# Five row places for the shared-expert tiles, with expert weight loads moved to the ACT queue and the shared low part moved to Pool

A Trainium2 kernel in raw Bass, reviewed for correctness before it was run.

## The reference

~~~python
import numpy as np
import jax
import jax.numpy as jnp
def _softmax(x, axis=-1):
    return jax.nn.softmax(x, axis=axis)
def _gelu(x):
    return jax.nn.gelu(x, approximate=True)
def _silu(x):
    return jax.nn.silu(x)
def _sigmoid(x):
    return jax.nn.sigmoid(x)
def _layernorm(x, axis=-1, eps=1e-05):
    m = jnp.mean(x, axis=axis, keepdims=True)
    v = jnp.var(x, axis=axis, keepdims=True)
    return (x - m) / jnp.sqrt(v + eps)
def _scatter_add(tgt, idx, src, axis=0):
    return tgt.at[idx].add(src)
def _segment_sum(src, seg, n):
    return jax.ops.segment_sum(src, seg, n)
kernel_name = 'mk_seq_postln_d1_jaxref_r4_386a6e'
def setup_inputs(seed: int=0):
    np.random.seed(seed)
    _w = jnp.asarray
    def _L0_attn_setup():
        import jax, jax.numpy as jnp
        import numpy as np
        B, N, D = (2, 1024, 512)
        H, DH, W = (8, 128, 128)
        SCALE = 8.0
        def _l2norm(t):
            return t / jnp.maximum(jnp.linalg.norm(t, axis=-1, keepdims=True), 1e-12)
        key = jax.random.key(seed)
        ks = jax.random.split(key, 5)
        return {'x': jax.random.normal(ks[0], (B, N, D), jnp.float32), 'Wq': jax.random.normal(ks[1], (H * DH, D), jnp.float32) * 0.02, 'Wkv': jax.random.normal(ks[2], (2 * H * DH, D), jnp.float32) * 0.02, 'q_scale': jnp.ones((DH,), jnp.float32), 'k_scale': jnp.ones((DH,), jnp.float32), 'Wg': jax.random.normal(ks[3], (H, D), jnp.float32) * 0.02, 'bg': jnp.zeros((H,), jnp.float32), 'Wo': jax.random.normal(ks[4], (D, H * DH), jnp.float32) * 0.02}
    _L0_attn_in = _L0_attn_setup()
    def _L0_ffn_setup():
        import jax, jax.numpy as jnp
        import numpy as np
        B, S, DIM = (2, 512, 512)
        INTER = 256
        E = 8
        K = 2
        N_SHARED = 1
        ROUTE_SCALE = 1.0
        key = jax.random.key(seed)
        ks = jax.random.split(key, 8)
        s_in = 1.0 / np.sqrt(DIM)
        s_hid = 1.0 / np.sqrt(INTER)
        return {'x': jax.random.normal(ks[0], (B, S, DIM), dtype=jnp.float32), 'gate_w': jax.random.normal(ks[1], (E, DIM), dtype=jnp.float32) * s_in, 'w1': jax.random.normal(ks[2], (E, INTER, DIM), dtype=jnp.float32) * s_in, 'w2': jax.random.normal(ks[3], (E, DIM, INTER), dtype=jnp.float32) * s_hid, 'w3': jax.random.normal(ks[4], (E, INTER, DIM), dtype=jnp.float32) * s_in, 'ws1': jax.random.normal(ks[5], (N_SHARED * INTER, DIM), dtype=jnp.float32) * s_in, 'ws2': jax.random.normal(ks[6], (DIM, N_SHARED * INTER), dtype=jnp.float32) * s_hid, 'ws3': jax.random.normal(ks[7], (N_SHARED * INTER, DIM), dtype=jnp.float32) * s_in}
    _L0_ffn_in = _L0_ffn_setup()
    _d = {'L0_attn_x': _L0_attn_in['x'], 'L0_attn_Wq': _L0_attn_in['Wq'], 'L0_attn_Wkv': _L0_attn_in['Wkv'], 'L0_attn_q_scale': _L0_attn_in['q_scale'], 'L0_attn_k_scale': _L0_attn_in['k_scale'], 'L0_attn_Wg': _L0_attn_in['Wg'], 'L0_attn_bg': _L0_attn_in['bg'], 'L0_attn_Wo': _L0_attn_in['Wo'], 'L0_ffn_gate_w': _L0_ffn_in['gate_w'], 'L0_ffn_w1': _L0_ffn_in['w1'], 'L0_ffn_w2': _L0_ffn_in['w2'], 'L0_ffn_w3': _L0_ffn_in['w3'], 'L0_ffn_ws1': _L0_ffn_in['ws1'], 'L0_ffn_ws2': _L0_ffn_in['ws2'], 'L0_ffn_ws3': _L0_ffn_in['ws3']}
    _x0 = _d['L0_attn_x']
    _d['L0_attn_x'] = jax.random.normal(jax.random.fold_in(jax.random.key(seed), 1), (4, 1024, 512), dtype=_x0.dtype)
    del _x0
    return _d
def reference(L0_attn_x, L0_attn_Wq, L0_attn_Wkv, L0_attn_q_scale, L0_attn_k_scale, L0_attn_Wg, L0_attn_bg, L0_attn_Wo, L0_ffn_gate_w, L0_ffn_w1, L0_ffn_w2, L0_ffn_w3, L0_ffn_ws1, L0_ffn_ws2, L0_ffn_ws3):
    def _L0_attn_ref(x, Wq, Wkv, q_scale, k_scale, Wg, bg, Wo):
        import jax, jax.numpy as jnp
        import numpy as np
        B, N, D = (2, 1024, 512)
        H, DH, W = (8, 128, 128)
        SCALE = 8.0
        def _l2norm(t):
            return t / jnp.maximum(jnp.linalg.norm(t, axis=-1, keepdims=True), 1e-12)
        b, n, _ = x.shape
        inner = H * DH
        q = (x @ Wq.T).reshape(b, n, H, DH).transpose(0, 2, 1, 3)
        kv = x @ Wkv.T
        k = kv[..., :inner].reshape(b, n, H, DH).transpose(0, 2, 1, 3)
        v = kv[..., inner:].reshape(b, n, H, DH).transpose(0, 2, 1, 3)
        q = _l2norm(q) * q_scale
        k = _l2norm(k) * k_scale
        nb = n // W
        qb = q.reshape(b, H, nb, W, DH)
        kb = k.reshape(b, H, nb, W, DH)
        vb = v.reshape(b, H, nb, W, DH)
        def look_around(t):
            prev = jnp.concatenate([jnp.zeros_like(t[:, :, :1]), t[:, :, :-1]], axis=2)
            return jnp.concatenate([prev, t], axis=3)
        kw, vw = (look_around(kb), look_around(vb))
        pos = jnp.arange(n).reshape(nb, W)
        pos_prev = jnp.concatenate([jnp.full((1, W), -1), pos[:-1]], axis=0)
        posk = jnp.concatenate([pos_prev, pos], axis=1)
        dist = pos[:, :, None] - posk[:, None, :]
        mask = (posk[:, None, :] >= 0) & (dist >= 0) & (dist <= W)
        sim = jnp.einsum('bhnid,bhnjd->bhnij', qb * SCALE, kw)
        sim = jnp.where(mask, sim, jnp.finfo(sim.dtype).min)
        attn = jax.nn.softmax(sim, axis=-1)
        o = jnp.einsum('bhnij,bhnjd->bhnid', attn, vw).reshape(b, H, n, DH)
        gates = jax.nn.sigmoid(jnp.einsum('bnd,hd->bhn', x, Wg) + bg[None, :, None])
        o = o * gates[..., None]
        o = o.transpose(0, 2, 1, 3).reshape(b, n, inner)
        return o @ Wo.T
    def _L0_ffn_ref(x, gate_w, w1, w2, w3, ws1, ws2, ws3):
        import jax, jax.numpy as jnp
        import numpy as np
        B, S, DIM = (2, 512, 512)
        INTER = 256
        E = 8
        K = 2
        N_SHARED = 1
        ROUTE_SCALE = 1.0
        shape = x.shape
        xf = x.reshape(-1, DIM)
        scores = jax.nn.softmax(xf @ gate_w.T, axis=-1)
        weights, idx = jax.lax.top_k(scores, K)
        weights = weights * ROUTE_SCALE
        h = jnp.einsum('td,eid->eti', xf, w1)
        g = jax.nn.silu(h) * jnp.einsum('td,eid->eti', xf, w3)
        eo = jnp.einsum('eti,edi->etd', g, w2)
        comb = jnp.einsum('tke,tk->te', jax.nn.one_hot(idx, E, dtype=xf.dtype), weights)
        y = jnp.einsum('etd,te->td', eo, comb)
        z = jax.nn.silu(xf @ ws1.T) * (xf @ ws3.T) @ ws2.T
        return (y + z).reshape(shape)
    x = L0_attn_x
    x = _layernorm(x + _L0_attn_ref(x, L0_attn_Wq, L0_attn_Wkv, L0_attn_q_scale, L0_attn_k_scale, L0_attn_Wg, L0_attn_bg, L0_attn_Wo), axis=-1)
    x = _layernorm(x + _L0_ffn_ref(x, L0_ffn_gate_w, L0_ffn_w1, L0_ffn_w2, L0_ffn_w3, L0_ffn_ws1, L0_ffn_ws2, L0_ffn_ws3), axis=-1)
    return x
_drawn_inputs = setup_inputs
def setup_inputs(seed=0):
    import zlib
    import numpy as np
    out = dict(_drawn_inputs(seed))
    spreads = {'L0_attn_q_scale': (1.0, 0.6), 'L0_attn_k_scale': (1.0, 0.6), 'L0_attn_bg': (0.0, 0.8)}
    factors = {'L0_attn_Wq': 2.705, 'L0_attn_Wg': 5.837}
    for name, (base, spread) in spreads.items():
        noise = np.random.default_rng([zlib.crc32(name.encode()), seed]).standard_normal(out[name].shape)
        drawn = base * np.exp(spread * noise) if base else spread * noise
        out[name] = jnp.asarray(drawn.astype(out[name].dtype))
    for name, factor in factors.items():
        out[name] = (out[name] * factor).astype(out[name].dtype)
    return out
~~~

## The kernel before

This version passed the check below.

Parts that the change does not touch are left out, as marked.

~~~python
from contextlib import ExitStack
import concourse.bass as bass
from concourse import mybir
ALU = mybir.AluOpType
ACT = mybir.ActivationFunctionType
F32 = mybir.dt.float32
F32R = mybir.dt.float32r
BF16 = mybir.dt.bfloat16
U32 = mybir.dt.uint32
I32 = mybir.dt.int32
AX_X = mybir.AxisListType.X
P = 128
D = 512
DC = D // P
H = 8
T = 4096
NT = T // P
BLOCKS = 8
E = 8
I = 256
IC = I // P
EPS = 1e-5
BIG = 1e38
GRP = 512
HPG = GRP // P
NX = (2 * T + E * (P - 1)) // P
NX += NX % 2
S1 = 12
G = 2
NG = NT // G
SLOTS = E * T + NX * P
NQ = NX + NT
NCOL = 3 * H * P + H + E
DG = D + E
NSC = 2 * NT
RS = 24
def block_kernel(nc, x, xT, wqkvT, woT, wo, wgT, bg, qs, ks, gateT, w13T, w2T, out):
    x2_d = nc.dram_tensor("x2_d", [T, D], F32, kind="Internal").ap()
    slot_d = nc.dram_tensor("slot_d", [SLOTS, 2], F32, kind="Internal").ap()
    eo_d = nc.dram_tensor("eo_d", [2 * T + NX * P, D], F32, kind="Internal").ap()
    z_d = nc.dram_tensor("z_d", [T, D], F32, kind="Internal").ap()
    with ExitStack() as ctx:
        def sem(name):
            return ctx.enter_context(nc.semaphore(name))
        def sbuf(stack, name, shape, dt=F32):
            return stack.enter_context(nc.sbuf_tensor(name, shape, dt))
        bank = [ctx.enter_context(nc.psum_tensor(f"bank{i}", [P, GRP], F32)) for i in range(8)]
# ... lines 48 to 159 left out
        idx_u = sbuf(sb, "idx_u", [P, NX], U32)
        dst_u = sbuf(sb, "dst_u", [P, NX], U32)
        slot_f = sbuf(sb, "slot_f", [P, 2, NX])
        slot_w = sbuf(sb, "slot_w", [P, NX])
        expert_of = sbuf(sb, "expert_of", [P, NX], I32)
        ones_e = sbuf(sb, "ones_e", [P, E])
        jp = sbuf(sb, "jp", [P, E])
        small = sbuf(sb, "small", [P, 6, E])
        small_i = sbuf(sb, "small_i", [P, 2, E], I32)
        blk_f = sbuf(sb, "blk_f", [P, E])
        blk_u = sbuf(sb, "blk_u", [P, E], U32)
        idxc = sbuf(sb, "idxc", [P, E, 1], U32)
        dstc = sbuf(sb, "dstc", [P, E, 1], U32)
        sbuf(sb, "to_the_shared_low_part", [P, 3 * H * P // 2 - NX * (E + 7) - 14 * E])
        sh13l = sbuf(sb, "sh13l", [P, DC, GRP], F32R)
        sb.close()
        wg_in = sem("wg_in")
        small_in = sem("small_in")
        consts = sem("consts")
        kv_clear = sem("kv_clear")
        ident0 = sem("ident0")
        w_in = [sem(f"w_in{i}") for i in range(6)]
        w_hi = sem("w_hi")
        w_lo = sem("w_lo")
        wg_split = sem("wg_split")
        qks_s = sem("qks_s")
        xt_in = [sem(f"xt_in{i}") for i in range(2)]
        xr_in = [sem(f"xr_in{i}") for i in range(2)]
        x_hi = sem("x_hi")
        x_lo = sem("x_lo")
        proj = sem("proj")
# ... lines 191 to 234 left out
        tok_zero = sem("tok_zero")
        route_const = sem("route_const")
        b_const = sem("b_const")
        blk_s = sem("blk_s")
        experts_s = sem("experts_s")
        scat = sem("scat")
        tok_in = sem("tok_in")
        sh_in = sem("sh_in")
        tok_turned = sem("tok_turned")
        idx_s = sem("idx_s")
        w13_in = [sem(f"w13_in{i}") for i in range(E)]
        f_hi = sem("f_hi")
        f_lo = sem("f_lo")
        sh2_in = sem("sh2_in")
        w2_in = sem("w2_in")
        bx_in = [sem(f"bx_in{i}") for i in range(4)]
        bxg_in = [sem(f"bxg_in{i}") for i in range(4)]
        idxc_s = sem("idxc_s")
        dstc_s = sem("dstc_s")
        tx_s = sem("tx_s")
        bx_hi = sem("bx_hi")
        bx_lo = sem("bx_lo")
        h_s = sem("h_s")
        sil_s = sem("sil_s")
        g_s = sem("g_s")
        tg_s = sem("tg_s")
        gt_s = sem("gt_s")
        eo_s = sem("eo_s")
        res_s2 = sem("res_s2")
        wres_s = sem("wres_s")
        eo_out = [sem(f"eo_out{i}") for i in range(2)]
# ... lines 266 to 279 left out
        PROJ = ["q0", "k0", "q1", "k1", "v0", "v1", "v2"]
        QKV_COLS = {"q0": 0, "k0": H * P, "q1": GRP, "k1": H * P + GRP, "v0": 2 * H * P, "v1": 2 * H * P + GRP,
                    "v2": 2 * H * P + GRP + GRP // 2}
        QKV_WIDTH = {"v1": GRP // 2, "v2": GRP // 2 + H + E}
        PROJ_QK = ["q0", "k0", "q1", "k1"]
        W_LOADS = ["q0", "k0", "q1", "k1", "v0", "v1"]
        def projected(s, name):
            return 7 * s + PROJ.index(name) + 1
        NW = 8
# ... lines 289 to 295 left out
            return 2 + RS * g + k
        def settled(eng):
            eng.sem_inc(turns[eng.engine], 1)
        def stages(s, middle):
            return (middle or s < NT), (middle or 1 <= s <= NT), (middle or s >= 2)
        def kind(q):
            return None if q < 0 or q >= NQ else "ex" if S1 <= q < S1 + NX else "sh"
        def row(q, q0):
            return q - S1 if kind(q0) == "ex" else q if q0 < S1 else q - NX
        def interior(q):
            return S1 + 4 <= q < S1 + NX - 4
        def taken(q, q0):
            return (res_s2 if kind(q0) == "sh" else wres_s), row(q, q0) + 1
        def stored(q, q0):
            return (eo_out if kind(q0) == "sh" else exo_out)[q0 % 2], 8 * (row(q, q0) - q0 % 2) + 16
        def landed(q, q0):
            return (bxg_in if kind(q0) == "ex" else bx_in)[q0 % 4], 4 * (row(q, q0) - q0 % 4) + 16
        def tile_steps(eng, step):
            for q in range(3, S1 + 4):
                step(q, q)
            with eng.Fori((S1 + 4) // 4, (S1 + NX - 4) // 4) as i:
                for k in range(4):
                    step(4 * i + k, S1 + 4 + k)
            for q in range(S1 + NX - 4, NQ + 1):
                step(q, q)
        PAIRS = NT // 2
        FIRST = S1 + NX
        SLOT_Q = S1 - 3
        EARLY = S1 // 2
        ORDER = [6, 0, 7, 1, 8, 9, 2, 10, 3, 11, 4, 12, 5, 13, 14, 15]
        AT = [3, 4, 5, 6, 7, 8, 10, 11, 12, 13, 14, 15, 16, 17, 18, 20]
        assert sorted(ORDER) == list(range(PAIRS))
        assert all(c < EARLY or at >= 2 * c + 2 - S1 for c, at in zip(ORDER, AT))
        AFTER = range(PAIRS, PAIRS + 2)
# ... lines 330 to 337 left out
        def _(sp):
            sp.dma_start(xt[:, 0, :, :], xT[:, 0:P].rearrange("(c p) n -> p c n", p=P)).then_inc(xt_in[0], 16)
            for n in range(NW):
                if n >= 6:
                    sp.wait_ge(w_lo, n - 5)
                if n < 6:
                    c0 = [0, H * P, GRP, H * P + GRP, 2 * H * P, 2 * H * P + GRP][n]
                    src = wqkvT[:, c0:c0 + GRP].rearrange("(c p) n -> p c n", p=P)
                else:
                    src = woT[(n - 6) * HPG * P:(n - 5) * HPG * P, :].rearrange("(c p) n -> p c n", p=P)
                sp.dma_start(stage[n % 6], src).then_inc(w_in[n % 6], 16)
            def weights(e):
                src = w13T[e, :, :].rearrange("(c p) n -> p c n", p=P)
                sp.dma_start(w13_f[e][:, :, :], src).then_inc(w13_in[e], 16)
            def load(q, q0):
                sp.dma_start(bx[:, q0 % 4, :], x2_d[bass.ds(row(q, q0) * P, P), :]).then_inc(bx_in[q0 % 4], 16)
            def store_rows(w, par):
                sp.wait_ge(x2_s, w + 1)
                settled(sp)
                sp.dma_start(x2_d[bass.ds(w * P, P), :], xr[:, par, 0:D]).then_inc(x2_out[par], 16)
            def step(s, j, middle=False, group=None):
                par = j % 2
                proj_on, attn_on, out_on = stages(s, middle)
                if middle or s + 1 < NT:
                    if middle or s >= 1:
                        sp.wait_ge(x_lo, s)
                        settled(sp)
                    sp.dma_start(xt[:, 1 - par, :, :],
                                 xT[:, bass.ds((s + 1) * P, P)].rearrange("(c p) n -> p c n", p=P))\
                      .then_inc(xt_in[1 - par], 16)
                if out_on:
                    store_rows(s - 2, par)
                if middle or s >= 2:
                    sp.wait_ge(x2_out[par], 16 * (s // 2) if not middle else 8 * (s - par))
                    settled(sp)
                sp.dma_start(xr[:, par, 0:D], x[bass.ds(s * P, P), :]).then_inc(xr_in[par], 16)
                if not middle and s == 0:
                    sp.dma_start(wo_n[:, :, :], wo.rearrange("(c p) k -> p c k", p=P)).then_inc(wo_n_in, 16)
                if not middle and s == 2:
                    sp.wait_ge(wog_s, 1)
                    sp.dma_start(sh_raw[:, :, :], w13T[E, :, :].rearrange("(c p) n -> p c n", p=P)).then_inc(sh_in, 16)
            in_steps(sp, step)
            sp.wait_ge(proj, 7 * NT)
            sp.wait_ge(x_lo, NT + 1)
            sp.wait_ge(ss_s, 4 * NT)
            for q in range(3):
                load(q, q)
            weights(0)
            weights(1)
            store_rows(NT - 2, 0)
            sp.wait_ge(sim_s, 4 * NT)
            sp.dma_start(sh2[:, :, :], w2T[E, :, :].rearrange("(c p) n -> p c n", p=P)).then_inc(sh2_in, 16)
            load(3, 3)
            weights(2)
            weights(3)
            store_rows(NT - 1, 1)
            sp.wait_ge(wo_s, 2 * NT)
            weights(4)
            def load_pair(n):
                b, c = n % 4, ORDER[n]
                if n >= 4:
                    sp.wait_ge(o_s, 2 * (n - 4) + 2)
                for dst, src in ((ga, eo_d), (gb, eo_d[T:2 * T, :])):
                    sp.dma_start(dst[:, b, :, :],
                                 src[c * 2 * P:(c + 1) * 2 * P, :].rearrange("(t p) n -> p t n", p=P))\
                      .then_inc(g_in[b], 16)
                if c < EARLY:
                    sp.dma_start(zl[:, b, :, :], z_d[c * 2 * P:(c + 1) * 2 * P, :].rearrange("(t p) n -> p t n", p=P))\
                      .then_inc(z_in[b], 16)
            def store_pair(n):
                c = ORDER[n]
                for k in range(2):
                    sp.wait_ge(o_s, 2 * n + k + 1)
                    sp.dma_start(out[(2 * c + k) * P:(2 * c + k + 1) * P, :], oo[:, n % 2, k, :]).then_inc(o_out[n % 2], 16)
            def combine(n):
                if 2 <= n:
                    store_pair(n - 2)
                if n + 2 < PAIRS:
                    load_pair(n + 2)
            def step(q, q0):
                par = q0 % 2
                if q0 == 3:
                    sp.wait_ge(res_s2, 1)
                    load(4, 4)
                if kind(q0 + 2) == "sh":
                    if kind(q0 - 2) == "sh":
                        sp.wait_ge(res_s2, row(q - 2, q0 - 2) + 1)
                    else:
                        sp.wait_ge(tx_s, q - 1)
                    load(q + 2, q0 + 2)
                if q0 in (3, 4, 5):
                    weights(q0 + 2)
                if 3 <= q0 < 3 + E:
                    e = q0 - 3
                    sp.dma_start(w2e[:, e, :, :], w2T[e, :, :].rearrange("(c p) n -> p c n", p=P)).then_inc(w2_in, 16)
                if 1 <= q0 <= S1:
                    for k in ((0, 1, 2) if q0 == 3 else (q0 - 1,)):
                        sp.wait_ge(*taken(k, k))
                        sp.dma_start(z_d[k * P:(k + 1) * P, :], eo[:, k % 2, :]).then_inc(eo_out[k % 2], 16)
                if q0 == FIRST + 2:
                    for i in range(2):
                        sp.wait_ge(exo_out[i], 16 * NX // 2)
                        sp.wait_ge(eo_out[i], 16 * S1 // 2)
                    sp.wait_ge(h_s, FIRST)
                    load_pair(0)
                    load_pair(1)
                if pair_at(q0) is not None:
                    combine(pair_at(q0))
            tile_steps(sp, step)
            for n in AFTER:
# ... lines 448 to 451 left out
        def _(pool):
# ... lines 453 to 464 left out
            split_x(0, 0, first=True)
            pool.memset(ident[:, :], 0.0).then_inc(ident0, 1)
            pool.memset(nhalf[:, :], -0.5).then_inc(consts, 1)
            pool.memset(mask[:, :, :], 0.0).then_inc(ident0, 1)
# ... lines 469 to 494 left out
            def table_constants():
                pool.wait_ge(wo_s, 2 * NT)
                pool.iota(jx[:, :, :], pattern=[[1, NX], [0, E]], base=0, channel_multiplier=0,
                          allow_small_or_imprecise_dtypes=True).then_inc(b_const, 1)
# ... lines 499 to 514 left out
            def next_ids(g):
                pool.wait_ge(scat, 32 * G * (g + 1))
                settled(pool)
                pool.tensor_scalar(rec[:, :, :, 0], rec[:, :, :, 0], float(G * P), None, ALU.add).then_inc(rec_id, 1)
            def power(n, first=False):
                pool.wait_ge(ssmax_s, n + 1)
# ... lines 521 to 541 left out
                power(4 * s + 2)
                if attn_on:
                    normalise(s - 1, 1)
                power(4 * s + 3)
                if middle or s + 1 < NT:
                    split_x(s + 1, 1 - par, first=(not middle and s == 0))
                if not middle and s == 1:
                    group_constants()
                if j == 0 and middle:
                    next_ids(group - 1)
                if j == 1 and group is not None:
                    if not middle:
                        pool.wait_ge(tok_zero, 16)
                    scatter_records(group, range(G))
            in_steps(pool, step)
            row_power(NT - 2)
            normalise(NT - 1, 0)
            normalise(NT - 1, 1)
            next_ids(NG - 3)
            row_power(NT - 1)
            def weight_low(e):
                pool.wait_ge(f_hi, e + 2)
                pool.tensor_tensor(w13l[:, e, :, :], w13_f[e][:, :, :], w13h[:, e, :, :].bitcast(F32),
                                   ALU.subtract).then_inc(f_lo, 1)
            table_constants()
            scatter_records(NG - 2, range(G))
            weight_low(0)
            next_ids(NG - 2)
            scatter_records(NG - 1, range(G))
            pool.wait_ge(blk_s, 1)
            pool.wait_ge(scat, 16 * NSC)
            pool.indirect_dma_start(out=slot_t[0:NX, :], out_offset=None, in_=slot_d.rearrange("(r c) a -> r (c a)", c=P),
                                    in_offset=bass.IndirectOffsetOnAxis(blk_u[0:NX, 0:1], 0)).then_inc(tok_in, 16)
            def gather(q, q0):
                b = q0 % 4
                pool.wait_ge(tx_s, q - 3)
                settled(pool)
                if S1 <= q0 < S1 + 4:
                    pool.wait_ge(res_s2, q0 - 3)
                pool.tensor_copy(idxc[:, b, :], idx_u[:, bass.ds(row(q, q0), 1)]).then_inc(idxc_s, 1)
                pool.wait_ge(idxc_s, row(q, q0) + 1)
                settled(pool)
                pool.indirect_dma_start(out=bx[:, b, :], out_offset=None, in_=x2_d,
                                        in_offset=bass.IndirectOffsetOnAxis(idxc[:, b, :], 0)).then_inc(bxg_in[b], 16)
            def scatter_results(q, q0):
                par = q0 % 2
                if q0 >= S1 + 2:
                    pool.wait_ge(*stored(q - 2, q0 - 2))
                    settled(pool)
                pool.tensor_copy(dstc[:, par, :], dst_u[:, bass.ds(row(q, q0), 1)]).then_inc(dstc_s, 1)
                pool.wait_ge(*taken(q, q0))
                settled(pool)
                pool.wait_ge(dstc_s, row(q, q0) + 1)
                settled(pool)
                pool.indirect_dma_start(out=eo_d, out_offset=bass.IndirectOffsetOnAxis(dstc[:, par, :], 0),
                                        in_=eo[:, par, :], in_offset=None).then_inc(exo_out[par], 16)
            def add_pair(n):
                b = n % 4
                pool.wait_ge(g_in[b], 32 * (n // 4) + 32)
                pool.tensor_tensor(ga[:, b, :, :], ga[:, b, :, :], gb[:, b, :, :], ALU.add).then_inc(gab_s, 1)
            def pair_power(n):
                pool.wait_ge(fve, n + 1)
# ... lines 604 to 626 left out
        def _(act):
# ... lines 628 to 632 left out
            def weight_high(n):
# ... lines 634 to 637 left out
                else:
                    act.wait_ge(w_lo, 6)
                    dst = woh[:, (n - 6) * HPG:(n - 5) * HPG, 0:D]
                act.activation(dst, stage[n % 6], ACT.Copy).then_inc(w_hi, 1)
            weight_high(0)
            act.wait_ge(wg_in, 32)
# ... lines 644 to 647 left out
            def weight_hi(e):
                act.wait_ge(w13_in[e], 16)
                act.activation(w13h[:, e, :, :], w13_f[e][:, :, :], ACT.Copy).then_inc(f_hi, 1)
            def split_b(q, q0):
                par = q0 % 2
                act.wait_ge(tx_s, q + 1)
                if q0 >= 2:
                    act.wait_ge(h_s, q - 1)
                act.activation(bh[:, par, :, :], bank[par][:, :], ACT.Copy).then_inc(bx_hi, 1)
            def squares(s, j, n, first=False):
                act.wait_ge(proj, projected(s, PROJ_QK[j]))
# ... lines 659 to 683 left out
            def o_high(u, g, first):
                act.wait_ge(pv_s, 2 * u + g + 1)
                if not first:
                    act.wait_ge(wo_s, 2 * u)
                act.activation(oh[:, g * HPG:(g + 1) * HPG, :], psO[:, :], ACT.Copy).then_inc(o_hi, 1)
            def v_copy(s, g, par, wait):
# ... lines 690 to 751 left out
            def turned(q, q0):
                par = q0 % 2
                act.wait_ge(tg_s, q + 1)
                if q0 >= 2:
                    act.wait_ge(eo_s, q - 1)
                act.activation(gT[:, par, :, :], bank[4 + par][:, 0:I], ACT.Copy).then_inc(gt_s, 1)
            def silu(q, q0):
                par = q0 % 2
                act.wait_ge(h_s, q + 1)
                if q0 >= 2:
                    act.wait_ge(tg_s, q - 1)
                act.activation(gg[:, par, :], bank[2 + par][:, 0:I], ACT.Silu).then_inc(sil_s, 1)
            act.wait_ge(sh_in, 16)
            act.wait_ge(proj, 7 * NT)
            act.wait_ge(x_lo, NT + 1)
            act.activation(sh13h[:, :, :], sh_raw[:, :, :], ACT.Copy).then_inc(f_hi, 1)
            u = NT - 1
            heads_T(u, 0, u % 2, True)
# ... lines 770 to 798 left out
                    normalise(n - 1)
            def step(q, q0):
                par = q0 % 2
                if q0 + 1 < NQ:
                    split_b(q + 1, q0 + 1)
                turned(q - 1, q0 - 1)
                if q0 < NQ:
                    silu(q, q0)
                if kind(q0 - 1) == "ex":
                    act.wait_ge(eo_s, q)
                    act.wait_ge(*stored(q - 3, q0 - 3))
                    act.activation(eo[:, 1 - par, :], bank[6 + 1 - par][:, :], ACT.Copy,
                                   scale=slot_w[:, bass.ds(row(q - 1, q0 - 1), 1)]).then_inc(wres_s, 1)
                if 3 <= q0 < 3 + E - 1:
                    weight_hi(q0 - 2)
                if pair_at(q0) is not None:
                    combine(pair_at(q0))
            tile_steps(act, step)
            for n in AFTER:
                combine(n)
        @block.tensor
        def _(pe):
            def turn_tokens(q, q0):
                par = q0 % 2
                pe.wait_ge(*landed(q, q0))
                if q0 >= 2:
                    pe.wait_ge(bx_lo, q - 1)
                for c in range(DC):
                    mm = pe.transpose(bank[par][:, c * P:(c + 1) * P], bx[:, q0 % 4, c * P:(c + 1) * P], ident[:, :])
                mm.then_inc(tx_s, 1)
            def expert_at(j):
                settled(pe)
                return nc.values_load(expert_of[0:1, bass.ds(j, 1)], engines=[mybir.EngineType.PE], min_val=0,
                                      max_val=E - 1, skip_runtime_bounds_check_because="it is a count cut off at E - 1")
            def hidden(q, q0):
                par = q0 % 2
                pe.wait_ge(bx_lo, q + 1)
                if q0 >= 2:
                    pe.wait_ge(g_s, q - 1)
                if q0 == 0:
                    pe.wait_ge(f_lo, 1)
                if q0 == S1:
                    pe.wait_ge(f_lo, E + 1)
                    pe.wait_ge(experts_s, 1)
                if kind(q0) == "ex":
# ... lines 844 to 847 left out
                for c in range(DC):
                    for k, (a, b) in enumerate(((bh, hi), (bh, lo), (bl, hi))):
                        mm = pe.matmul(bank[2 + par][:, :], a[:, par, c, :], b[:, c, :], start=(c == 0 and k == 0),
                                       stop=(c == DC - 1 and k == 2))
                mm.then_inc(h_s, 1)
            def turn_g(q, q0):
                par = q0 % 2
# ... lines 855 to 857 left out
                for m in range(IC):
                    mm = pe.transpose(bank[4 + par][:, m * P:(m + 1) * P], gg[:, par, m * P:(m + 1) * P], ident[:, :])
                mm.then_inc(tg_s, 1)
            def expert_out(q, q0):
                par = q0 % 2
# ... lines 863 to 867 left out
                if q0 == S1:
                    pe.wait_ge(w2_in, 16 * E)
                if kind(q0) == "ex":
                    w2 = w2e[:, bass.ds(expert_at(row(q, q0)), 1), :, :].rearrange("p a c n -> p (a c) n")
                else:
                    w2 = sh2[:, :, :]
                for m in range(IC):
                    mm = pe.matmul(bank[6 + par][:, :], gT[:, par, m, :], w2[:, m, :], start=(m == 0), stop=(m == IC - 1))
                mm.then_inc(eo_s, 1)
            def count_choices(g, out):
                pe.wait_ge(route_const, 6)
# ... lines 879 to 883 left out
                for t in range(G):
                    mm = pe.matmul(out[:, G * E:G * E + E], ones[:, :], both_e[:, t, :], start=(t == 0), stop=(t == G - 1))
                mm.then_inc(counts, 1)
            def project(s, name, par, first, s_out=False, group=None):
                b = psY if name == "v2" else psA[0 if name in ("q0", "q1", "v0") else 1]
# ... lines 889 to 912 left out
                for c in range(DC):
                    for k, (a, wt) in enumerate(((xh, wh), (xh, wl), (xl, wh))):
                        mm = pe.matmul(b[:, 0:n], a[:, par, c, :], wt[:, c, cols], start=(c == 0 and k == 0),
                                       stop=(c == DC - 1 and k == 2))
                mm.then_inc(proj, 1)
            def sum_gate():
                pe.wait_ge(ident0, 1)
                pe.wait_ge(wg_in, 32)
                for c in range(DC):
                    mm = pe.matmul(psO[:, 0:E], all_ones[:, :], wgs[:, 1, c, :], start=(c == 0), stop=(c == DC - 1))
                mm.then_inc(gate_sum, 1)
            def gate_of_wo():
                pe.wait_ge(wo_n_in, 16)
                pe.wait_ge(gate_centred, 1)
                for h in range(H):
                    for c in range(DC):
                        mm = pe.matmul(psO[:, h * E:(h + 1) * E], wo_n[:, c, h * P:(h + 1) * P], wgs[:, 1, c, :],
                                       start=(c == 0), stop=(c == DC - 1))
                mm.then_inc(wog_s, 1)
            def turn_qk(u, g, first):
                for b in range(2):
# ... lines 934 to 938 left out
                    for h in range(HPG):
                        mm = pe.transpose(psT[b][:, h * P:(h + 1) * P], qkn[:, 2 * g + b, h * P:(h + 1) * P],
                                          ident[:, :])
                    mm.then_inc(tr_s, 1)
            def scores(u, g, first):
                pe.wait_ge(trev, 4 * u + 2 * g + 2)
                if first and g == 0:
                    pe.wait_ge(kv_clear, 2)
                for b in range(2):
                    if not (first and g == 0):
                        pe.wait_ge(masked, 8 * u + 4 * (g - 1) + 2 * b + 2)
                    for hh in range(2):
                        h = g * HPG + 2 * b + hh
                        for k, (a, w) in enumerate(((qTh, kTh), (qTh, kTl), (qTl, kTh))):
                            mm = pe.matmul(psS[b][:, hh * 2 * P:(hh + 1) * 2 * P], a[:, h, :], w[:, :, h, :],
                                           start=(k == 0), stop=(k == 2))
                    mm.then_inc(sim_s, 1)
            def turn_p(u, g):
                pe.wait_ge(pn_s, 2 * u + g + 1)
                for b in range(2):
# ... lines 959 to 962 left out
                    for hh in range(2):
                        for k in range(2):
                            mm = pe.transpose(psT[b][:, (2 * hh + k) * P:(2 * hh + k + 1) * P],
                                              pp[:, g * HPG + 2 * b + hh, k * P:(k + 1) * P], ident[:, :])
                    mm.then_inc(pt_s, 1)
            def values(u, g, first):
                pe.wait_ge(ptev, 4 * u + 2 * g + 2)
# ... lines 970 to 974 left out
                for hh in range(HPG):
                    for k in range(2):
                        mm = pe.matmul(psO[:, hh * P:(hh + 1) * P], vv[:, k, g * HPG + hh, :],
                                       pT[:, hh, k * P:(k + 1) * P], start=(k == 0), stop=(k == 1))
                mm.then_inc(pv_s, 1)
            def project_out(w, first, last=False, group=None):
                pe.wait_ge(o_lo, 2 * w + 2)
# ... lines 982 to 990 left out
                for out, cols in ((psA[1][:, 0:DG - D // 2], slice(D // 2, DG)), (psY[:, 0:D // 2], slice(0, D // 2))):
                    for h in range(H):
                        for k, (a, b) in enumerate(((oh, woh), (oh, wol), (ol, woh))):
                            mm = pe.matmul(out, a[:, h, :], b[:, h, cols], start=(h == 0 and k == 0),
                                           stop=(h == H - 1 and k == 2))
                    mm.then_inc(wo_s, 1)
            def step(s, j, middle=False, group=None):
                par = j % 2
# ... lines 999 to 1083 left out
        def _(dve):
# ... lines 1085 to 1106 left out
            def weight_lo(e):
                dve.wait_ge(f_hi, e + 2)
                dve.tensor_tensor(w13l[:, e, :, :], w13_f[e][:, :, :], w13h[:, e, :, :].bitcast(F32),
                                  ALU.subtract).then_inc(f_lo, 1)
            def split_b(q, q0):
                par = q0 % 2
                dve.wait_ge(bx_hi, q + 1)
# ... lines 1114 to 1116 left out
            def sums(s, j, first=False):
# ... lines 1118 to 1124 left out
                if not first:
                    dve.wait_ge(rn_s, n)
                dve.tensor_scalar(ssmax[:, :], ssum[:, :], 1e-24, None, ALU.max).then_inc(ssmax_s, 1)
            def scale(s, j, attn_on):
                n = 4 * s + j
# ... lines 1130 to 1135 left out
            def heads_low(u, g, upar, first):
# ... lines 1137 to 1142 left out
                dve.scalar_tensor_tensor(out=qTl[:, heads, :].rearrange("p h d -> p (h d)"), in0=psT[0][:, :],
                                         scalar=qks[:, 0:1], in1=qTh[:, heads, :].rearrange("p h d -> p (h d)").bitcast(F32),
                                         op0=ALU.mult, op1=ALU.subtract).then_inc(trev, 1)
                dve.wait_ge(qk_hi, 4 * u + 2 * g + 2)
                dve.tensor_tensor(kTl[:, upar, heads, :].rearrange("p h d -> p (h d)"), psT[1][:, :],
# ... lines 1148 to 1165 left out
            def gate_scale(u, g, first):
# ... lines 1167 to 1170 left out
                dve.scalar_tensor_tensor(out=gden[:, c], in0=ez[:, c], scalar=1.0, in1=esum[:, c],
                                         op0=ALU.add, op1=ALU.mult).then_inc(gden_s, 1)
                dve.wait_ge(gden_s, 2 * u + g + 1)
                if not first:
                    dve.wait_ge(pn_s, 2 * (u - 1) + g + 1)
                dve.reciprocal(gs[:, c], gden[:, c]).then_inc(gs_s, 1)
            def o_low(u, g):
                dve.wait_ge(o_hi, 2 * u + g + 1)
                dve.tensor_tensor(ol[:, g * HPG:(g + 1) * HPG, :].rearrange("p h d -> p (h d)"), psO[:, :],
                                  oh[:, g * HPG:(g + 1) * HPG, :].rearrange("p h d -> p (h d)").bitcast(F32),
                                  ALU.subtract).then_inc(o_lo, 1)
            def add_gate(s, par, first=False, early=False):
                dve.wait_ge(v_s, 2 * s + 2)
# ... lines 1184 to 1186 left out
                if not early:
                    dve.wait_ge(lg_read, s - 1)
                dve.tensor_copy(xr[:, par, D:DG], psY[:, GRP // 2 + H:GRP // 2 + H + E]).then_inc(z_read, 1)
            def first_tile():
                sums(0, 0, True)
# ... lines 1192 to 1203 left out
            def layernorm_stats(src, n, bn, m, v, prev):
# ... lines 1205 to 1209 left out
                if prev:
                    dve.wait_ge(prev, n)
                dve.tensor_scalar(vareps[:, :], mv[:, 1:2], EPS, None, ALU.add).then_inc(v, 1)
            def add_rows(w, par, half):
                if half == 0:
                    dve.wait_ge(wo_s, 2 * w + 1)
                    dve.wait_ge(xr_in[par], 8 * (w - par) + 16)
                    dve.wait_ge(z_read, w + 1)
                    dve.tensor_tensor(xr[:, par, D // 2:DG], psA[1][:, 0:DG - D // 2], xr[:, par, D // 2:DG], ALU.add)\
                       .then_inc(res_s, 1)
                else:
                    dve.wait_ge(wo_s, 2 * w + 2)
                    dve.tensor_tensor(xr[:, par, 0:D // 2], psY[:, 0:D // 2], xr[:, par, 0:D // 2], ALU.add)\
                       .then_inc(res_s, 1)
# ... lines 1224 to 1226 left out
            def finish_rows(w, par, t):
# ... lines 1228 to 1230 left out
                dve.wait_ge(x2_s, w + 1)
                dve.tensor_copy(logits[:, t, :], xr[:, par, D:DG]).then_inc(lg_read, 1)
            wide = [P, G, E]
            def per_tile(ap):
# ... lines 1235 to 1275 left out
            def step(s, j, middle=False, group=None):
# ... lines 1277 to 1314 left out
                if u_first:
                    dve.wait_ge(wog_hi, 1)
                    dve.tensor_tensor(wol[:, :, D:DG], psO[:, 0:H * E].rearrange("p (h e) -> p h e", e=E),
                                      woh[:, :, D:DG].bitcast(F32), ALU.subtract).then_inc(wog_lo, 1)
                o_low(u, 0)
                if j == 0 and group is not None:
# ... lines 1321 to 1333 left out
                dve.wait_ge(mask_s, i + 1)
            in_steps(dve, step)
            def gate_hidden(q, q0):
                par = q0 % 2
                dve.wait_ge(sil_s, q + 1)
                dve.tensor_tensor(gg[:, par, :], bank[2 + par][:, I:2 * I], gg[:, par, :], ALU.mult).then_inc(g_s, 1)
            def add_residual(q, q0):
                par = q0 % 2
                dve.wait_ge(eo_s, q + 1)
                if q0 < S1:
                    if q0 >= 2:
                        dve.wait_ge(*stored(q - 2, q0 - 2))
                    dst = eo[:, par, :]
                else:
                    dst = zs[:, q0 - FIRST, :]
                dve.tensor_tensor(dst, bank[6 + par][:, :], bx[:, q0 % 4, :], ALU.add).then_inc(res_s2, 1)
            u = NT - 1
            heads_low(u, 0, u % 2, False)
            dve.wait_ge(f_hi, 1)
            dve.tensor_tensor(sh13l[:, :, :], sh_raw[:, :, :], sh13h[:, :, :].bitcast(F32), ALU.subtract).then_inc(f_lo, 1)
            add_rows(u - 1, 0, 0)
            add_rows(u - 1, 0, 1)
            row_stats(u - 1, 0, False)
            mask_max(u, 0, u % 2, False)
            heads_low(u, 1, u % 2, False)
            finish_rows(u - 1, 0, 0)
            mask_max(u, 1, u % 2, False)
            gate_scale(u, 0, False)
            split_b(0, 0)
            split_b(1, 1)
            gate_scale(u, 1, False)
            route_choose(NG - 2)
            o_low(u, 0)
            o_low(u, 1)
            gate_hidden(0, 0)
            gate_hidden(1, 1)
            split_b(2, 2)
            add_rows(u, 1, 0)
            route_rank(NG - 2, psA[1][:, DG - D // 2:], NG - 1)
            add_rows(u, 1, 1)
            row_stats(u, 1, False)
            finish_rows(u, 1, 1)
            route_shift(NG - 1, 18)
            route_slots(NG - 2)
# ... lines 1378 to 1418 left out
            def total(n):
# ... lines 1420 to 1424 left out
                else:
                    dve.wait_ge(res_s2, 2 * ORDER[n] + 2)
                dve.tensor_tensor(z, z, ga[:, n % 4, :, :], ALU.add).then_inc(y_s, 1)
                dve.wait_ge(y_s, n + 1)
                for k in range(2):
# ... lines 1430 to 1436 left out
                if n > 0:
                    dve.wait_ge(frs, n)
                dve.tensor_scalar(ve2[:, :], mv2[:, b, :, 1], EPS, None, ALU.add).then_inc(fve, 1)
            def mean_share(n):
                b = n % 2
# ... lines 1442 to 1474 left out
_INS = ["x", "xT", "wqkvT", "woT", "wo", "wgT", "bg", "qs", "ks", "gateT", "w13T", "w2T"]
def kernel(**inputs):
# ... lines 1477 to 1501 left out
    for name in _INS:
        arr = _np.ascontiguousarray(laid[name])
        arrays[f"in_{name}"] = arr
        args.append(nc.dram_tensor(f"in_{name}", arr.shape, _mybir.dt.from_np(arr.dtype), kind="ExternalInput").ap())
    out = nc.dram_tensor("out_0", (T, D), F32, kind="ExternalOutput").ap()
# ... lines 1507 to 1510 left out
~~~

## The change

The shared-expert tiles get a fifth row buffer, `bx2`, so the sync engine can load rows three tiles ahead instead of two. New helpers `place`, `rows_of` and `place_free` compute which buffer a tile uses and which semaphore value frees it, for both loads and gathers. Expert weight loads `w13` 4 to 7 and all of `w2` move from the sync queue to the ACT queue to relieve the sync engine. The shared `sh13l` subtraction moves from the vector engine to Pool, and `split_b(0, 0)` is issued earlier on the vector engine.

~~~diff
--- before.py
+++ after.py
@@ -171,8 +171,10 @@
         idxc = sbuf(sb, "idxc", [P, E, 1], U32)
         dstc = sbuf(sb, "dstc", [P, E, 1], U32)
         sbuf(sb, "to_the_shared_low_part", [P, 3 * H * P // 2 - NX * (E + 7) - 14 * E])
         sh13l = sbuf(sb, "sh13l", [P, DC, GRP], F32R)
+        sbuf(sb, "to_the_end_of_xr", [P, 2, DG])
+        bx2 = sbuf(sb, "bx2", [P, 1, D])
         sb.close()
         wg_in = sem("wg_in")
         small_in = sem("small_in")
         consts = sem("consts")
@@ -246,9 +248,9 @@
         f_hi = sem("f_hi")
         f_lo = sem("f_lo")
         sh2_in = sem("sh2_in")
         w2_in = sem("w2_in")
-        bx_in = [sem(f"bx_in{i}") for i in range(4)]
+        bx_in = [sem(f"bx_in{i}") for i in range(5)]
         bxg_in = [sem(f"bxg_in{i}") for i in range(4)]
         idxc_s = sem("idxc_s")
         dstc_s = sem("dstc_s")
         tx_s = sem("tx_s")
@@ -307,10 +309,22 @@
         def taken(q, q0):
             return (res_s2 if kind(q0) == "sh" else wres_s), row(q, q0) + 1
         def stored(q, q0):
             return (eo_out if kind(q0) == "sh" else exo_out)[q0 % 2], 8 * (row(q, q0) - q0 % 2) + 16
+        def place(q0):
+            return q0 % 4 if kind(q0) == "ex" else row(q0, q0) % 5
+        def rows_of(q0):
+            b = place(q0)
+            return bx[:, b, :] if b < 4 else bx2[:, b - 4, :]
         def landed(q, q0):
-            return (bxg_in if kind(q0) == "ex" else bx_in)[q0 % 4], 4 * (row(q, q0) - q0 % 4) + 16
+            if kind(q0) == "ex":
+                return bxg_in[q0 % 4], 4 * (row(q, q0) - q0 % 4) + 16
+            return bx_in[place(q0)], 16 * (row(q, q0) // 5 + 1)
+        def place_free(q, q0):
+            if kind(q0) == "ex" and q0 >= S1 + 4:
+                return tx_s, q - 3
+            before = max(p for p in range(q0) if place(p) == place(q0))
+            return (res_s2, row(before, before) + 1) if kind(before) == "sh" else (tx_s, before + 1)
         def tile_steps(eng, step):
             for q in range(3, S1 + 4):
                 step(q, q)
             with eng.Fori((S1 + 4) // 4, (S1 + NX - 4) // 4) as i:
@@ -349,9 +363,9 @@
             def weights(e):
                 src = w13T[e, :, :].rearrange("(c p) n -> p c n", p=P)
                 sp.dma_start(w13_f[e][:, :, :], src).then_inc(w13_in[e], 16)
             def load(q, q0):
-                sp.dma_start(bx[:, q0 % 4, :], x2_d[bass.ds(row(q, q0) * P, P), :]).then_inc(bx_in[q0 % 4], 16)
+                sp.dma_start(rows_of(q0), x2_d[row(q, q0) * P:(row(q, q0) + 1) * P, :]).then_inc(bx_in[place(q0)], 16)
             def store_rows(w, par):
                 sp.wait_ge(x2_s, w + 1)
                 settled(sp)
                 sp.dma_start(x2_d[bass.ds(w * P, P), :], xr[:, par, 0:D]).then_inc(x2_out[par], 16)
@@ -391,9 +405,9 @@
             weights(2)
             weights(3)
             store_rows(NT - 1, 1)
             sp.wait_ge(wo_s, 2 * NT)
-            weights(4)
+            load(4, 4)
             def load_pair(n):
                 b, c = n % 4, ORDER[n]
                 if n >= 4:
                     sp.wait_ge(o_s, 2 * (n - 4) + 2)
@@ -415,22 +429,12 @@
                 if n + 2 < PAIRS:
                     load_pair(n + 2)
             def step(q, q0):
                 par = q0 % 2
-                if q0 == 3:
-                    sp.wait_ge(res_s2, 1)
-                    load(4, 4)
-                if kind(q0 + 2) == "sh":
-                    if kind(q0 - 2) == "sh":
-                        sp.wait_ge(res_s2, row(q - 2, q0 - 2) + 1)
-                    else:
-                        sp.wait_ge(tx_s, q - 1)
-                    load(q + 2, q0 + 2)
-                if q0 in (3, 4, 5):
-                    weights(q0 + 2)
-                if 3 <= q0 < 3 + E:
-                    e = q0 - 3
-                    sp.dma_start(w2e[:, e, :, :], w2T[e, :, :].rearrange("(c p) n -> p c n", p=P)).then_inc(w2_in, 16)
+                for k in ((5, 6) if q0 == 3 else (q0 + 3,)):
+                    if kind(k) == "sh":
+                        sp.wait_ge(*place_free(k, k))
+                        load(k, k)
                 if 1 <= q0 <= S1:
                     for k in ((0, 1, 2) if q0 == 3 else (q0 - 1,)):
                         sp.wait_ge(*taken(k, k))
                         sp.dma_start(z_d[k * P:(k + 1) * P, :], eo[:, k % 2, :]).then_inc(eo_out[k % 2], 16)
@@ -553,8 +557,10 @@
                     if not middle:
                         pool.wait_ge(tok_zero, 16)
                     scatter_records(group, range(G))
             in_steps(pool, step)
+            pool.wait_ge(f_hi, 1)
+            pool.tensor_tensor(sh13l[:, :, :], sh_raw[:, :, :], sh13h[:, :, :].bitcast(F32), ALU.subtract).then_inc(f_lo, 1)
             row_power(NT - 2)
             normalise(NT - 1, 0)
             normalise(NT - 1, 1)
             next_ids(NG - 3)
@@ -573,12 +579,10 @@
             pool.indirect_dma_start(out=slot_t[0:NX, :], out_offset=None, in_=slot_d.rearrange("(r c) a -> r (c a)", c=P),
                                     in_offset=bass.IndirectOffsetOnAxis(blk_u[0:NX, 0:1], 0)).then_inc(tok_in, 16)
             def gather(q, q0):
                 b = q0 % 4
-                pool.wait_ge(tx_s, q - 3)
+                pool.wait_ge(*place_free(q, q0))
                 settled(pool)
-                if S1 <= q0 < S1 + 4:
-                    pool.wait_ge(res_s2, q0 - 3)
                 pool.tensor_copy(idxc[:, b, :], idx_u[:, bass.ds(row(q, q0), 1)]).then_inc(idxc_s, 1)
                 pool.wait_ge(idxc_s, row(q, q0) + 1)
                 settled(pool)
                 pool.indirect_dma_start(out=bx[:, b, :], out_offset=None, in_=x2_d,
@@ -810,8 +814,18 @@
                     act.activation(eo[:, 1 - par, :], bank[6 + 1 - par][:, :], ACT.Copy,
                                    scale=slot_w[:, bass.ds(row(q - 1, q0 - 1), 1)]).then_inc(wres_s, 1)
                 if 3 <= q0 < 3 + E - 1:
                     weight_hi(q0 - 2)
+                if q0 == 3:
+                    act.wait_ge(wo_s, 2 * NT)
+                if q0 in (3, 4):
+                    for e in (2 * q0 - 2, 2 * q0 - 1):
+                        act.dma_start(w13_f[e][:, :, :], w13T[e, :, :].rearrange("(c p) n -> p c n", p=P))\
+                           .then_inc(w13_in[e], 16)
+                if 5 <= q0 < 9:
+                    for e in (2 * q0 - 10, 2 * q0 - 9):
+                        act.dma_start(w2e[:, e, :, :], w2T[e, :, :].rearrange("(c p) n -> p c n", p=P))\
+                           .then_inc(w2_in, 16)
                 if pair_at(q0) is not None:
                     combine(pair_at(q0))
             tile_steps(act, step)
             for n in AFTER:
@@ -823,9 +837,9 @@
                 pe.wait_ge(*landed(q, q0))
                 if q0 >= 2:
                     pe.wait_ge(bx_lo, q - 1)
                 for c in range(DC):
-                    mm = pe.transpose(bank[par][:, c * P:(c + 1) * P], bx[:, q0 % 4, c * P:(c + 1) * P], ident[:, :])
+                    mm = pe.transpose(bank[par][:, c * P:(c + 1) * P], rows_of(q0)[:, c * P:(c + 1) * P], ident[:, :])
                 mm.then_inc(tx_s, 1)
             def expert_at(j):
                 settled(pe)
                 return nc.values_load(expert_of[0:1, bass.ds(j, 1)], engines=[mybir.EngineType.PE], min_val=0,
@@ -1345,22 +1359,20 @@
                         dve.wait_ge(*stored(q - 2, q0 - 2))
                     dst = eo[:, par, :]
                 else:
                     dst = zs[:, q0 - FIRST, :]
-                dve.tensor_tensor(dst, bank[6 + par][:, :], bx[:, q0 % 4, :], ALU.add).then_inc(res_s2, 1)
+                dve.tensor_tensor(dst, bank[6 + par][:, :], rows_of(q0), ALU.add).then_inc(res_s2, 1)
             u = NT - 1
             heads_low(u, 0, u % 2, False)
-            dve.wait_ge(f_hi, 1)
-            dve.tensor_tensor(sh13l[:, :, :], sh_raw[:, :, :], sh13h[:, :, :].bitcast(F32), ALU.subtract).then_inc(f_lo, 1)
             add_rows(u - 1, 0, 0)
             add_rows(u - 1, 0, 1)
             row_stats(u - 1, 0, False)
             mask_max(u, 0, u % 2, False)
             heads_low(u, 1, u % 2, False)
             finish_rows(u - 1, 0, 0)
             mask_max(u, 1, u % 2, False)
+            split_b(0, 0)
             gate_scale(u, 0, False)
-            split_b(0, 0)
             split_b(1, 1)
             gate_scale(u, 1, False)
             route_choose(NG - 2)
             o_low(u, 0)
~~~

## The check

The check is the build for the chip, then a run in the instruction-level simulator with its race detector on. The run must end, and the outputs must be finite and agree with the reference within bounds. The ways it can end:

A. it passes
B. a data race: two accesses to the same memory (SBUF, PSUM or DRAM) that nothing orders, a PSUM bank conflict among them
C. a semaphore race: a wait that different increments can meet, or an increment or clear that is not ordered with a wait and can change what the wait sees
D. deadlock or hang: instructions wait on each other for ever, whether the build finds the cycle, the simulator stops, or the run times out
E. NaN or inf turns up in an output or on the way
F. wrong values: finite, but they differ from the reference by more than the check allows
G. a read of memory that was never written or still holds another tile's data, or an access out of bounds
H. the build refuses the kernel: no space, an operand or instruction that the hardware rules do not allow, or a check of the builder such as low-precision accumulation
I. the chip stops the program with an error

## The review, before the run

Constants: NX = 72, S1 = 12, FIRST = 84, NQ = 104. Tiles 0–11 and 84–103 are shared and tiles 12–83 are expert tiles.

**Row places, shared to shared.** Early rows 0–11 use places 0,1,2,3,4,0,1,2,3,4,0,1. `load(k)` for k = 5..11 waits for `res_s2` of tile k−5, a distance of five. `landed` asks for `16 * (row // 5 + 1)` on `bx_in[place]`, which matches one load per five rows. A place's next load is issued only after the PE has passed the previous wait on that semaphore. Safe.

**Row places, expert to shared.** Tiles 84, 85, 87 and 88 wait on `tx_s` of tiles 82, 83, 80 and 81. Tile 86 uses `bx2` and waits on `res_s2` 10. From tile 89 on, the wait is again on the residual five back. Each needs only work done well before. Safe.

**Row places, shared to expert.** This is the place that deserves the least trust. Expert tiles keep `q0 % 4`, while shared tiles now use `row % 5`.
- Tile 12 takes place 0, last held by tile 10 (10 % 5 = 0), so `place_free(12, 12)` is `(res_s2, 11)`.
- Tile 13 takes place 1, last held by tile 11, so it waits on `(res_s2, 12)`.
- Tiles 14 and 15 follow tiles 7 and 8.

The old code asked gather 12 for `res_s2` 9 (tile 8), a distance of four. Now it is two. The buffer is protected, but the wait must also be reachable:
- `gather(12)` needs `res_s2` ≥ 11, which is `add_residual(10)`.
- `add_residual(10)` waits `eo_s` ≥ 11, which is `expert_out(10)` on the PE.
- `expert_out(10)` multiplies `gT` of tile 10, written by `turned(10, 10)` on ACT.
- ACT runs `turned(q - 1, q0 - 1)` in step 11, after `split_b(q + 1, q0 + 1)`, which is `split_b(12, 12)`.
- `split_b(12, 12)` does `act.wait_ge(tx_s, q + 1)`, so `tx_s` ≥ 13, which is `turn_tokens(12)`.
- `turn_tokens(12)` waits `landed(12, 12)`, `bxg_in[0]` ≥ 16, and only `gather(12)` increments that.

The chain closes on itself. Tiles up to 15 are plain Python steps in program order. `res_s2` comes only from `add_residual`, once per shared tile, so no other increment can lift it to 11. Whatever the hidden PE order is, ACT's visible order forces `turn_tokens(q + 1)` ahead of `expert_out(q - 1)`. A two-tile reuse distance gated on the residual cannot be met. Tile 13 has the same cycle through tile 11.

**`sh13l` on Pool.** It waits `f_hi` 1, which ACT raises after `proj` 7·NT and `x_lo` NT+1. Before, Pool's next call `row_power(NT - 2)` needed vector work that came after the vector engine's own `f_hi` wait. So Pool waiting here adds no cycle. Pool's `weight_low(0)` follows it in order, so `f_lo` ≥ 1 still means the shared part. Whether the memory under `sh13l` was ordered only by waits of the vector engine that Pool does not make cannot be seen; this is a small race risk.

**ACT weight loads.** `w13_f[4..7]` are issued in steps 3 and 4, before `weight_hi(4)` in step 6. ACT takes `wo_s` 2·NT first, and its `h_s` wait implies `f_lo` 1, so `sh_raw` is already read. `w2_in` still totals 16·E before step S1. Safe as far as shown.

**`bx2`.** It lies past the end of `xr` and is first written after `wo_s` 2·NT. What lies under it is not shown. The first-phase attention data is done by then. Low risk.

**Shapes and numerics.** `rows_of` gives [P, D] in both cases and the arithmetic is unchanged. One added semaphore is negligible.

Chances: A 4%, B 6%, C 2%, D 84%, E 0.5%, F 1%, G 1%, H 1%, I 0.5%.

Forecast: D

## The result

The version deadlocked.

~~~text
DeadlockException: Deadlock detected!
simulate(): machine quiescent with 7 timeline(s) still parked — deadlock:
  core 0 I-1909: parked on SemWait { wait: SyncWait { sync_type: semaphore, id: 200, ant_name: Some("tx_s"), wait_mode: sem_ge_imm, wait_value: Some(13), wait_reg: None }, receive_overhead_ns: 4 }
  core 0 I-231: parked on SemWait { wait: SyncWait { sync_type: semaphore, id: 209, ant_name: Some("res_s2"), wait_mode: sem_ge_imm, wait_value: Some(11), wait_reg: None }, receive_overhead_ns: 0 }
  core 0 I-4808: parked on SemWait { wait: SyncWait { sync_type: semaphore, id: 194, ant_name: Some("bxg_in0"), wait_mode: sem_ge_imm, wait_value: Some(16), wait_reg: None }, receive_overhead_ns: 12 }
  core 0 I-7803: parked on SemWait { wait: SyncWait { sync_type: semaphore, id: 201, ant_name: Some("bx_hi"), wait_mode: sem_ge_imm, wait_value: Some(13), wait_reg: None }, receive_overhead_ns: 7 }
  core 0 I-7805: parked on DeviceAcquire { device: Engine { engine: DVE, component: WAIT_STAGE }, role: OTHER, parts: DeviceParts { mask: 65535, mode: 0 } }
  core 0 I-7807: parked on DeviceAcquire { device: Engine { engine: DVE, component: WAIT_STAGE }, role: OTHER, parts: DeviceParts { mask: 65535, mode: 0 } }
  core 0 I-805: parked on SemWait { wait: SyncWait { sync_type: semaphore, id: 209, ant_name: Some("res_s2"), wait_mode: sem_ge_imm, wait_value: Some(11), wait_reg: None }, receive_overhead_ns: 8 }
  Core 0: PE waits for PL, PL waits for DVE, DVE waits for ACT, ACT waits for PE.
  The program has branches, so an instruction said to be still to come may never run.
  Core 0: PE is stuck at I-4808 (EventSemaphore, just before kernel.py:841): bxg_in0 (Sem194) is 0 and must be >= 16. PL I-811 (DMACopy, kernel.py:588) would add 16, but comes 4 instructions after I-805, where PL is stuck; 2 more instructions would add to it.
  Core 0: PL is stuck at I-805 (EventSemaphore, just before kernel.py:585): res_s2 (Sem209) is 10 and must be >= 11. DVE I-7808 (TensorTensor, kernel.py:1363) would add 1, but comes 3 instructions after I-7803, where DVE is stuck; 21 more instructions would add to it.
  Core 0: DVE is stuck at I-7803 (TensorTensor, kernel.py:1128): bx_hi (Sem201) is 12 and must be >= 13. ACT I-1910 (Activation, kernel.py:660) would add 1, but comes 1 instruction after I-1909, where ACT is stuck; 31 more instructions would add to it.
[cut]
~~~

## The repair

A later version passed the same check. Against the failing version:

~~~diff
--- before.py
+++ after.py
@@ -305,25 +305,25 @@
         def row(q, q0):
             return q - S1 if kind(q0) == "ex" else q if q0 < S1 else q - NX
         def interior(q):
             return S1 + 4 <= q < S1 + NX - 4
         def taken(q, q0):
             return (res_s2 if kind(q0) == "sh" else wres_s), row(q, q0) + 1
         def stored(q, q0):
             return (eo_out if kind(q0) == "sh" else exo_out)[q0 % 2], 8 * (row(q, q0) - q0 % 2) + 16
         def place(q0):
-            return q0 % 4 if kind(q0) == "ex" else row(q0, q0) % 5
+            return (q0 + 2) % 4 if kind(q0) == "ex" else row(q0, q0) % 5
         def rows_of(q0):
             b = place(q0)
             return bx[:, b, :] if b < 4 else bx2[:, b - 4, :]
         def landed(q, q0):
             if kind(q0) == "ex":
-                return bxg_in[q0 % 4], 4 * (row(q, q0) - q0 % 4) + 16
+                return bxg_in[place(q0)], 4 * (row(q, q0) - q0 % 4) + 16
             return bx_in[place(q0)], 16 * (row(q, q0) // 5 + 1)
         def place_free(q, q0):
             if kind(q0) == "ex" and q0 >= S1 + 4:
                 return tx_s, q - 3
             before = max(p for p in range(q0) if place(p) == place(q0))
             return (res_s2, row(before, before) + 1) if kind(before) == "sh" else (tx_s, before + 1)
         def tile_steps(eng, step):
             for q in range(3, S1 + 4):
                 step(q, q)
@@ -573,19 +573,19 @@
             scatter_records(NG - 2, range(G))
             weight_low(0)
             next_ids(NG - 2)
             scatter_records(NG - 1, range(G))
             pool.wait_ge(blk_s, 1)
             pool.wait_ge(scat, 16 * NSC)
             pool.indirect_dma_start(out=slot_t[0:NX, :], out_offset=None, in_=slot_d.rearrange("(r c) a -> r (c a)", c=P),
                                     in_offset=bass.IndirectOffsetOnAxis(blk_u[0:NX, 0:1], 0)).then_inc(tok_in, 16)
             def gather(q, q0):
-                b = q0 % 4
+                b = place(q0)
                 pool.wait_ge(*place_free(q, q0))
                 settled(pool)
                 pool.tensor_copy(idxc[:, b, :], idx_u[:, bass.ds(row(q, q0), 1)]).then_inc(idxc_s, 1)
                 pool.wait_ge(idxc_s, row(q, q0) + 1)
                 settled(pool)
                 pool.indirect_dma_start(out=bx[:, b, :], out_offset=None, in_=x2_d,
                                         in_offset=bass.IndirectOffsetOnAxis(idxc[:, b, :], 0)).then_inc(bxg_in[b], 16)
             def scatter_results(q, q0):
                 par = q0 % 2
~~~

## Which parts matter

Each of these was run through the same check:

- only the part of the repair at lines 314 to 314 (from `return q0 % 4 if kind(q0) == "ex" else row(q0, q0) % 5`) of the failing version: failed with a data race ("RaceCondition: Single-core race (core 0) / WRITE(bx) without proper synchronization with prior op READ(bx) which is PE instruction #6811, but this WRITE is only synchronized with PE instructions through #6810. The current op is SDMA packets on SWDGE queue 0 (qPoolDynamic) engines 0,1,2,3,4,5,6,7,8,9,10,11,12,13,14,15 (#66 on engine 0). / Prior Instruction I-4753 :  PE Matmult wait:S[bx_lo]>=9 out=[dt.float32@bank0_set:[[512, 128], [1, 128]]] in=[dt.float32@ident_set:[[128, 128], [1, 128]], dt.float32@bx_set:[[2048, 128], [1, 128]]] start_tensor_calc=True")
- only the part of the repair at lines 320 to 320 (from `return bxg_in[q0 % 4], 4 * (row(q, q0) - q0 % 4) + 16`) of the failing version: deadlocked, as before
- only the part of the repair at lines 582 to 582 (from `b = q0 % 4`) of the failing version: deadlocked, as before
- the repair without its part at lines 314 to 314 (from `return q0 % 4 if kind(q0) == "ex" else row(q0, q0) % 5`) of the failing version: deadlocked, as before
- the repair without its part at lines 320 to 320 (from `return bxg_in[q0 % 4], 4 * (row(q, q0) - q0 % 4) + 16`) of the failing version: deadlocked, as before
- the repair without its part at lines 582 to 582 (from `b = q0 % 4`) of the failing version: failed with a data race ("RaceCondition: Single-core race (core 0) / WRITE(bx) without proper synchronization with prior op READ(bx) which is PE instruction #6811, but this WRITE is only synchronized with PE instructions through #6810. The current op is SDMA packets on SWDGE queue 0 (qPoolDynamic) engines 0,1,2,3,4,5,6,7,8,9,10,11,12,13,14,15 (#66 on engine 0). / Prior Instruction I-4753 :  PE Matmult wait:S[bx_lo]>=9 out=[dt.float32@bank0_set:[[512, 128], [1, 128]]] in=[dt.float32@ident_set:[[128, 128], [1, 128]], dt.float32@bx_set:[[2048, 128], [1, 128]]] start_tensor_calc=True")

## Why

**The lines.** Two rules decide where a tile's rows lie, and they disagree at the border between shared and expert tiles:

`return q0 % 4 if kind(q0) == "ex" else row(q0, q0) % 5`

Shared tiles 10 and 11 take places 10 % 5 = 0 and 11 % 5 = 1. Expert tiles 12 and 13 take 12 % 4 = 0 and 13 % 4 = 1. So `place_free(12, 12)` finds tile 10 as the last holder and returns `(res_s2, 11)`, the residual of a tile only two back. The old gather 12 asked for `res_s2` 9, the residual of tile 8.

**The order on each engine.**
- Pool: in `gather(12)` the `place_free` wait (I-805, just before line 585) comes four instructions before the DMA I-811 (line 588) that raises `bxg_in[0]`.
- PE: in `turn_tokens(12)` the `landed` wait (I-4808, `bxg_in0` >= 16) comes before the transposes, whose last one raises `tx_s` to 13.
- ACT: in `split_b(12)` the wait `tx_s` >= 13 (I-1909) comes one instruction before the copy I-1910 that raises `bx_hi` to 13.
- DVE: I-7803, the `split_b(12)` subtraction waiting for `bx_hi` >= 13, comes three instructions before I-7808, the `add_residual` that would lift `res_s2` from 10 to 11, which is tile 10's.

PE therefore waits for Pool, Pool for DVE, DVE for ACT and ACT for PE. The tool counts 21 more instructions that would add to `res_s2`; `add_residual` is the only code shown that raises it, and 22 of the 32 shared tiles are still to come, so these fit its later calls, which come after I-7808. I-231, also parked on `res_s2` >= 11, fits the sync engine's store of tile 10 to `z_d` through `taken(10, 10)`. It waits on the cycle and is not part of it.

**The repair.** The cure is line 314, `(q0 + 2) % 4`. Tiles 12, 13, 14 and 15 then take places 2, 3, 0 and 1, last held by tiles 7, 8, 10 and 11. The waits become `res_s2` 8, 9, 11 and 12, at distances 5, 5, 4 and 4. The buffers stay guarded, so this removes the cycle and does not merely quiet the check.

Lines 320 and 582 must move with it, because they name the semaphore and the destination by `q0 % 4` and not by `place`.
- While line 314 is unrepaired, `place(q0)` equals `q0 % 4`, so either line alone, or both together, changes nothing. Those three runs deadlocked.
- With line 314 but not line 582, gather 12 still writes `bx[:, 0, :]`, where tile 10 lies, after waiting only for `res_s2` 8. Both such runs raced against a PE read carrying `wait:S[bx_lo]>=9`, which is `q - 1` for `turn_tokens(10)`.
- With lines 314 and 582 but not line 320, `turn_tokens(12)` waits on `bxg_in[0]`, which gather 14 is the first to raise, and gather 14 waits for `res_s2` 11. By this reading the same cycle closes through gather 14. That run deadlocked, but its message is not printed.

**Not the cause.** The `sh13l` subtraction on Pool, the weight loads on ACT, the earlier `split_b(0, 0)` and `bx2` itself all stay in the version that passed.

**Not settled.** The step bodies of PE, Pool and DVE for these tiles are left out; their order around tile 12 rests on the tool's report. Other cures, such as buffers of their own for the expert tiles, have no run shown.

## On a chip

The fault would hang a chip too: the cycle lies in the semaphore waits and the program order of four engines, and no timing breaks it. This rests on the code and the tool's report; the Trainium skill's page "Debugging Trainium Hangs" lists an unsatisfiable set of semaphore waits as a cause of kernel hangs, which end in an execute timeout. No chip run is shown.

## The review in hindsight

The forecast and the cause were right. The deciding step was to run `place_free` with real tile numbers at the border: "Tile 12 takes place 0, last held by tile 10 (10 % 5 = 0), so `place_free(12, 12)` is `(res_s2, 11)`". The review then asked not only whether the wait protects the buffer but whether it can be reached.

The arm it followed differs from the one the tool reports. The review went from `add_residual(10)` through `expert_out(10)` to `turned(10)`, which ACT runs after `split_b(12)` in step 11. The tool shows DVE stopped earlier in its own order, at the `split_b(12)` subtraction ahead of `add_residual(10)`. That order lies in lines left out above. Both arms meet at ACT's wait for `tx_s` 13, so the conclusion is the same.

One sentence is too strong: "only `gather(12)` increments that". Gathers 16, 20 and so on also raise `bxg_in[0]`; the point holds because Pool issues them after `gather(12)`.

## What to carry to other kernels

When one buffer ring gets a new period while a second user of the same buffers keeps its own, compute the last holder of each place at every switch between the two. A wait derived from that holder can protect the buffer and still be unreachable, so compare the reuse distance with how far the pipeline runs ahead on each engine. When the mapping changes, check that the destination, the landing semaphore and the free condition all follow the same mapping: here, repairing some of them without the others raced or deadlocked.
